# Packing two accumulation parts of the dense edge-count stage into one PSUM bank

A Trainium2 kernel in Tile, reviewed for correctness before it was run.

## The reference

~~~python
import numpy as np
import jax
import jax.numpy as jnp
def _softmax(x, axis=-1):
    return jax.nn.softmax(x, axis=axis)
def _gelu(x):
    return jax.nn.gelu(x, approximate=True)
def _silu(x):
    return jax.nn.silu(x)
def _sigmoid(x):
    return jax.nn.sigmoid(x)
def _layernorm(x, axis=-1, eps=1e-05):
    m = jnp.mean(x, axis=axis, keepdims=True)
    v = jnp.var(x, axis=axis, keepdims=True)
    return (x - m) / jnp.sqrt(v + eps)
def _scatter_add(tgt, idx, src, axis=0):
    return tgt.at[idx].add(src)
def _segment_sum(src, seg, n):
    return jax.ops.segment_sum(src, seg, n)
kernel_name = 'mk_gnn_resnorm_d1_gnn_r8_608c05'
def setup_inputs(seed: int=0):
    np.random.seed(seed)
    _w = jnp.asarray
    def _rec_inputs():
        import jax
        import jax.numpy as jnp
        _gk = jax.random.key(seed)
        x = -0.0002928 + 1 * jax.random.normal(jax.random.fold_in(_gk, 1), (6250, 256), jnp.float32)
        src = jax.random.randint(jax.random.fold_in(_gk, 2), (200000,), 0, 6250, jnp.int32)
        dst = jnp.minimum((6250 * jax.random.uniform(jax.random.fold_in(_gk, 3), (200000,)) ** 2.0).astype(jnp.int32), 49999)
        _o = jnp.argsort(dst, stable=True)
        src = src[_o]
        dst = dst[_o]
        return (x, src, dst)
    x, src, dst = _rec_inputs()
    def _L0_gnn_setup():
        import jax, jax.numpy as jnp
        import numpy as np
        N_NODES = 2048
        N_EDGES = 32768
        D_IN = 256
        D = 256
        H = 512
        E = 64
        TOP_K = 2
        CAP = 1024
        BN_EPS = 1e-05
        def _moe_ff(x, Wg, bg, w1, b1, w2, b2):
            N = x.shape[0]
            logits = x @ Wg + bg
            vals, idx = jax.lax.top_k(logits, TOP_K)
            gates = jax.nn.softmax(vals, axis=-1)
            e_flat = idx.reshape(-1)
            g_flat = gates.reshape(-1)
            tok = jnp.arange(N * TOP_K) // TOP_K
            order = jnp.argsort(e_flat)
            e_s, tok_s, g_s = (e_flat[order], tok[order], g_flat[order])
            counts = jnp.bincount(e_flat, length=E)
            offs = jnp.concatenate([jnp.zeros((1,), counts.dtype), jnp.cumsum(counts)[:-1]])
            rank = jnp.arange(N * TOP_K) - offs[e_s]
            valid = rank < CAP
            slot = jnp.where(valid, e_s * CAP + rank, E * CAP)
            buf = jnp.zeros((E * CAP + 1, D), x.dtype).at[slot].set(x[tok_s])
            h = buf[:E * CAP].reshape(E, CAP, D)
            h1 = jax.nn.gelu(jnp.einsum('ecd,edh->ech', h, w1) + b1[:, None, :], approximate=False)
            h2 = jnp.einsum('ech,ehd->ecd', h1, w2) + b2[:, None, :]
            out_buf = h2.reshape(E * CAP, D)
            y_s = jnp.where(valid[:, None], out_buf[jnp.minimum(slot, E * CAP - 1)], 0.0)
            return jnp.zeros((N, D), x.dtype).at[tok_s].add(g_s[:, None] * y_s)
        def _forward(feats, W_gc, b_gc, W_res, b_res, Wg, bg, w1, b1, w2, b2, gamma, beta, src, dst):
            n = feats.shape[0]
            ones = jnp.ones((src.shape[0],), feats.dtype)
            deg_out = jnp.clip(jax.ops.segment_sum(ones, src, num_segments=n), 1.0)
            deg_in = jnp.clip(jax.ops.segment_sum(ones, dst, num_segments=n), 1.0)
            h = feats * jax.lax.rsqrt(deg_out)[:, None]
            m = jax.ops.segment_sum(h[src], dst, num_segments=n) * jax.lax.rsqrt(deg_in)[:, None]
            gc = m @ W_gc + b_gc
            x = gc + (feats @ W_res + b_res)
            core = _moe_ff(x, Wg, bg, w1, b1, w2, b2)
            y = x + core
            mean = jnp.mean(y, axis=0)
            var = jnp.mean((y - mean) ** 2, axis=0)
            return (y - mean) * jax.lax.rsqrt(var + BN_EPS) * gamma + beta
        key = jax.random.key(seed)
        ks = jax.random.split(key, 16)
        s = lambda d: 1.0 / np.sqrt(d)
        inp = {'feats': jax.random.normal(ks[0], (N_NODES, D_IN), jnp.float32), 'W_gc': jax.random.normal(ks[1], (D_IN, D), jnp.float32) * s(D_IN), 'b_gc': jnp.zeros((D,), jnp.float32), 'W_res': jax.random.normal(ks[2], (D_IN, D), jnp.float32) * s(D_IN), 'b_res': jnp.zeros((D,), jnp.float32), 'Wg': jax.random.normal(ks[3], (D, E), jnp.float32) * s(D), 'bg': jnp.zeros((E,), jnp.float32), 'w1': jax.random.normal(ks[4], (E, D, H), jnp.float32) * s(D), 'b1': jnp.zeros((E, H), jnp.float32), 'w2': jax.random.normal(ks[5], (E, H, D), jnp.float32) * s(H), 'b2': jnp.zeros((E, D), jnp.float32), 'gamma': jnp.ones((D,), jnp.float32), 'beta': jnp.zeros((D,), jnp.float32), 'src': jax.random.randint(ks[6], (N_EDGES,), 0, N_NODES), 'dst': jax.random.randint(ks[7], (N_EDGES,), 0, N_NODES)}
        return inp
    _L0_gnn_all = _L0_gnn_setup()
    _L0_gnn_in = {k: v for k, v in _L0_gnn_all.items() if k in ('W_gc', 'b_gc', 'W_res', 'b_res', 'Wg', 'bg', 'w1', 'b1', 'w2', 'b2', 'gamma', 'beta')}
    del _L0_gnn_all
    return {'x': x, 'src': src, 'dst': dst, 'L0_gnn_W_gc': _L0_gnn_in['W_gc'], 'L0_gnn_b_gc': _L0_gnn_in['b_gc'], 'L0_gnn_W_res': _L0_gnn_in['W_res'], 'L0_gnn_b_res': _L0_gnn_in['b_res'], 'L0_gnn_Wg': _L0_gnn_in['Wg'], 'L0_gnn_bg': _L0_gnn_in['bg'], 'L0_gnn_w1': _L0_gnn_in['w1'], 'L0_gnn_b1': _L0_gnn_in['b1'], 'L0_gnn_w2': _L0_gnn_in['w2'], 'L0_gnn_b2': _L0_gnn_in['b2'], 'L0_gnn_gamma': _L0_gnn_in['gamma'], 'L0_gnn_beta': _L0_gnn_in['beta']}
def reference(x, src, dst, L0_gnn_W_gc, L0_gnn_b_gc, L0_gnn_W_res, L0_gnn_b_res, L0_gnn_Wg, L0_gnn_bg, L0_gnn_w1, L0_gnn_b1, L0_gnn_w2, L0_gnn_b2, L0_gnn_gamma, L0_gnn_beta):
    import jax
    import jax.numpy as jnp
    def _L0_gnn_ref(feats, W_gc, b_gc, W_res, b_res, Wg, bg, w1, b1, w2, b2, gamma, beta, src, dst):
        import jax, jax.numpy as jnp
        import numpy as np
        N_NODES = 2048
        N_EDGES = 32768
        D_IN = 256
        D = 256
        H = 512
        E = 64
        TOP_K = 2
        CAP = 1024
        BN_EPS = 1e-05
        def _moe_ff(x, Wg, bg, w1, b1, w2, b2):
            N = x.shape[0]
            logits = x @ Wg + bg
            vals, idx = jax.lax.top_k(logits, TOP_K)
            gates = jax.nn.softmax(vals, axis=-1)
            e_flat = idx.reshape(-1)
            g_flat = gates.reshape(-1)
            tok = jnp.arange(N * TOP_K) // TOP_K
            order = jnp.argsort(e_flat)
            e_s, tok_s, g_s = (e_flat[order], tok[order], g_flat[order])
            counts = jnp.bincount(e_flat, length=E)
            offs = jnp.concatenate([jnp.zeros((1,), counts.dtype), jnp.cumsum(counts)[:-1]])
            rank = jnp.arange(N * TOP_K) - offs[e_s]
            valid = rank < CAP
            slot = jnp.where(valid, e_s * CAP + rank, E * CAP)
            buf = jnp.zeros((E * CAP + 1, D), x.dtype).at[slot].set(x[tok_s])
            h = buf[:E * CAP].reshape(E, CAP, D)
            h1 = jax.nn.gelu(jnp.einsum('ecd,edh->ech', h, w1) + b1[:, None, :], approximate=False)
            h2 = jnp.einsum('ech,ehd->ecd', h1, w2) + b2[:, None, :]
            out_buf = h2.reshape(E * CAP, D)
            y_s = jnp.where(valid[:, None], out_buf[jnp.minimum(slot, E * CAP - 1)], 0.0)
            return jnp.zeros((N, D), x.dtype).at[tok_s].add(g_s[:, None] * y_s)
        def _forward(feats, W_gc, b_gc, W_res, b_res, Wg, bg, w1, b1, w2, b2, gamma, beta, src, dst):
            n = feats.shape[0]
            ones = jnp.ones((src.shape[0],), feats.dtype)
            deg_out = jnp.clip(jax.ops.segment_sum(ones, src, num_segments=n), 1.0)
            deg_in = jnp.clip(jax.ops.segment_sum(ones, dst, num_segments=n), 1.0)
            h = feats * jax.lax.rsqrt(deg_out)[:, None]
            m = jax.ops.segment_sum(h[src], dst, num_segments=n) * jax.lax.rsqrt(deg_in)[:, None]
            gc = m @ W_gc + b_gc
            x = gc + (feats @ W_res + b_res)
            core = _moe_ff(x, Wg, bg, w1, b1, w2, b2)
            y = x + core
            mean = jnp.mean(y, axis=0)
            var = jnp.mean((y - mean) ** 2, axis=0)
            return (y - mean) * jax.lax.rsqrt(var + BN_EPS) * gamma + beta
        return _forward(feats, W_gc, b_gc, W_res, b_res, Wg, bg, w1, b1, w2, b2, gamma, beta, src, dst)
    x = _layernorm(x + _L0_gnn_ref(x, L0_gnn_W_gc, L0_gnn_b_gc, L0_gnn_W_res, L0_gnn_b_res, L0_gnn_Wg, L0_gnn_bg, L0_gnn_w1, L0_gnn_b1, L0_gnn_w2, L0_gnn_b2, L0_gnn_gamma, L0_gnn_beta, src, dst), axis=-1)
    return x
_drawn_inputs = setup_inputs
def setup_inputs(seed=0):
    import zlib
    import numpy as np
    out = dict(_drawn_inputs(seed))
    spreads = {'L0_gnn_b_gc': (0.0, 0.1),
     'L0_gnn_b_res': (0.0, 0.1),
     'L0_gnn_bg': (0.0, 0.1),
     'L0_gnn_b1': (0.0, 0.1),
     'L0_gnn_b2': (0.0, 0.1),
     'L0_gnn_gamma': (1.0, 0.2),
     'L0_gnn_beta': (0.0, 0.1)}
    factors = {}
    for name, (base, spread) in spreads.items():
        noise = np.random.default_rng([zlib.crc32(name.encode()), seed]).standard_normal(out[name].shape)
        drawn = base * np.exp(spread * noise) if base else spread * noise
        out[name] = jnp.asarray(drawn.astype(out[name].dtype))
    for name, factor in factors.items():
        out[name] = (out[name] * factor).astype(out[name].dtype)
    return out
~~~

## The kernel before

This version passed the check below.

Parts that the change does not touch are left out, as marked.

~~~python
from contextlib import ExitStack
import concourse.bass as bass
import concourse.tile as tile
from concourse import mybir
from concourse.bass import ds
from concourse.masks import make_identity
from concourse._compat import with_exitstack
F32 = mybir.dt.float32
F32R = mybir.dt.float32r
BF16 = mybir.dt.bfloat16
FP16 = mybir.dt.float16
I32 = mybir.dt.int32
U32 = mybir.dt.uint32
AF = mybir.ActivationFunctionType
ALU = mybir.AluOpType
AX = mybir.AxisListType
PSUM = bass.MemoryType.PSUM
DRAM = bass.MemoryType.DRAM
DVE_E = mybir.EngineType.DVE
SP_E = mybir.EngineType.SP
PE_E = mybir.EngineType.PE
ACT_E = mybir.EngineType.Activation
N = 6250
TP = 125
NT = N // TP
D = 256
H = 512
E = 64
CAP = 1024
BN_EPS = 1e-5
LN_EPS = 1e-5
NE = 200000
NGR = 1568
NGU = -(-NE // 128)
WIN = 128
ACW = N + WIN
PAD = 16384
FAR = float(1 << 20)
BIG = 1024.0
EXACT = 2048.0
MAGIC = 12582912.0
LEAD = 76.0
PAIRS = 8
MARGIN = 48
SIZES = ((1, 416), (2, 400), (3, 368), (5, 352), (7, 320), (10, 288), (12, 272), (17, 256), (21, 240), (25, 224), (31, 208), (34, 192), (40, 176), (45, 160), (46, 144), (50, 128), (63, 112), (64, 80))
FIRST = max(s for r, s in SIZES)
MOST = -(-FIRST // 128)
HAVE = [max(r for r, s in SIZES if s > 128 * k) for k in range(1, MOST)]
ENDS = [r + sum(min(r, h) for h in HAVE) for r in HAVE]
COLS = E + sum(HAVE)
FULL = CAP // 128
MOSTU = 2047.0
AHEAD = 4
EARLY = 4
OPENING = 40
def _place(r):
    return r + sum(min(r, h) for h in HAVE), 1 + sum(r < h for h in HAVE), next(s for a, s in SIZES if r < a)
SYNCED = mybir.DependencyInfo(mybir.DependencyClass.Sync, mybir.DependencyReason.DATA)
def _node(g):
    return N * min(1.0, g * 128 / NE) ** 2
def _plan():
# ... lines 62 to 67 left out
    def fits(g, k, w, n):
        return span(g + (n - 1) * k, k) <= w and spread(g, (n - 1) * k) + 1.0 + w <= WIN
    def cost(k, w, n):
        return max(12.6 + n * k * (0.021 + w * 0.0208), 5.0 + n * (0.2 + w * 0.03), 4.0 + n * (0.18 + k * (0.09 + w * 0.035)))
# ... lines 72 to 91 left out
    while g < NGU:
        k = 1
        while g + k < NGU and span(g, k + 1) <= WIN:
            k += 1
        gather.append((g, k))
        g += k
    return dense, gather, pe
DENSE, GATHER, DENSE_PE = _plan()
GD = GATHER[0][0]
ND = len(DENSE)
WMAX = max(c[2] for c in DENSE)
NPM = -(-max(c[3] for c in DENSE) // 8) * 8
NC = ND + len(GATHER)
LG = -(-GD // 32) * 32
LANES = 18
BELOW = [max(0, int(_node(c[0]) - MARGIN) // TP) for c in DENSE]
ABOVE = [NT] + [-(-int(_node(c[0]) + WIN + MARGIN) // TP) for c in GATHER[:-1]]
LOW = [b * TP for b in BELOW] + [0] * len(GATHER)
HIGH = [N] * ND + [a * TP - WIN for a in ABOVE[1:]] + [N]
@with_exitstack
def gnn_moe_kernel(ctx, tc, x_in, src, dst, bases, nexts, firsts, parts, lasts, W_gc, b_gc, W_res, b_res, Wg, bg, w1, b1, w2, b2,
                   gamma, beta, out):
    nc = tc.nc
    V, S, G, T = nc.vector, nc.scalar, nc.gpsimd, nc.tensor
# ... lines 116 to 130 left out
    dram = ctx.enter_context(tc.tile_pool(name="dram", bufs=1, space=DRAM))
    h_dram = dram.tile([N + 1, 2 * D], F32, name="h_dram")
    z_dram = dram.tile([ACW, D + 2], F32, name="z_dram")
    r_dram = dram.tile([N, D], F32, name="r_dram")
    x_dram = dram.tile([N, D], F32, name="x_dram")
    mis_dram = dram.tile([128, NGR], F32, name="mis_dram")
    y_dram = dram.tile([2 * N + 128 * COLS, D], F32, name="y_dram")
    const = ctx.enter_context(tc.tile_pool(name="const", bufs=1))
    ident = const.tile([128, 128], F32, name="ident")
    make_identity(nc, ident)
    iota_f = const.tile([128, 128], F32, name="iota_f")
    G.iota(iota_f, pattern=[[1, 128]], base=0, channel_multiplier=0,
           allow_small_or_imprecise_dtypes=True)
    iota_h = const.tile([128, NT * WMAX, 2], FP16, name="iota_h")
# ... lines 145 to 148 left out
    iota_2 = const.tile([128, 128, 2], BF16, name="iota_2")
    V.tensor_copy(iota_2, iota_f[:, :, None].to_broadcast([128, 128, 2]))
    pidx = const.tile([128, 1], F32, name="pidx")
    G.iota(pidx, pattern=[[0, 1]], base=0, channel_multiplier=1,
           allow_small_or_imprecise_dtypes=True)
    top = const.tile([TP, NT, 2], F32, name="top")
    topi = const.tile([TP, NT, 2], U32, name="topi")
    bsum = const.tile([128, 2], F32, name="bsum")
    wgate = const.tile([128, 2, E], F32, name="wgate")
    bgate = const.tile([TP, E], F32, name="bgate")
    with tc.tile_pool(name="edges", bufs=1) as ep, ExitStack() as later:
        srcg = ep.tile([128, NGR - GD], I32, name="srcg")
        nc.scalar.dma_start(out=srcg, in_=src[:, GD:])
        key = ep.tile([128, GD + GD % 2], FP16, name="key")
        keyg = ep.tile([128, NGR - GD], FP16, name="keyg")
        lo_b = ep.tile([128, LG], BF16, name="lo_b")
        okc = ep.tile([128, ND], F32, name="okc")
        places = ep.tile([ND, NPM], I32, name="places")
        base_i = ep.tile([1, NC], I32, name="base_i")
        step_i = ep.tile([1, ND], I32, name="step_i")
        shift = ep.tile([128, NC + 1], F32, name="shift")
        okd = ep.tile([128, 1], F32, name="okd")
        s_out = ep.tile([TP, NT], F32, name="s_out")
        some = ep.tile([1, 1], I32, name="some")
        redo = ep.tile([1, 1], I32, name="redo")
# ... lines 174 to 188 left out
        hrow = ep.tile([TP, NT, 2 * D + 2], F32R, name="hrow")
        manual = later.enter_context(ExitStack())
        manual.enter_context(tc.manual_schedule())
        nmis = ep.tile([128, 3], F32, name="nmis")
        held_by = nmis[:, 2:3]
        off_place = ep.tile([1, 1], F32, name="off_place")
        with tc.tile_pool(name="late", bufs=1) as lp, tc.tile_pool(name="both", bufs=2) as bp, \
                tc.tile_pool(name="deg", bufs=1) as dp, tc.tile_pool(name="hot", bufs=2) as hp, \
                tc.tile_pool(name="ld", bufs=2) as ld, \
                tc.tile_pool(name="ps_deg", bufs=1, space=PSUM) as ps_deg, \
                tc.tile_pool(name="ps_a", bufs=2, space=PSUM) as ps_a:
            ones = dp.tile([128, max(NC, NPM)], F32, name="ones")
            V.memset(ones, 1.0)
            following = lp.tile([128, NGR], F32, name="following", tag="dst")
            hi = lp.tile([128, NGR], F32, name="hi", tag="b")
            zeros = lp.tile([128, D + 2], F32, name="zeros")
            unfit = lp.tile([128, GD], FP16, name="unfit")
            fit = lp.tile([128, NGR - GD], FP16, name="fit")
            kd = dp.tile([128, GD], FP16, name="kd")
            kc = dp.tile([128, GD], FP16, name="kc")
            past = dp.tile([128, NGR - GD], FP16, name="past")
            srcf = dp.tile([128, NGR], F32, name="srcf")
            HEAD = 128
            srci = dp.tile([128, HEAD], I32, name="srci")
            nc.sync.dma_start(out=srci, in_=src[:, :HEAD])
            G.dma_start(out=srcf[:, HEAD:], in_=src[:, HEAD:])
            first = dp.tile([128, NC], F32, name="first")
            G.dma_start(out=first, in_=firsts.to_broadcast([128, NC]))
            base = dp.tile([128, GD], F32, name="base")
            G.dma_start(out=base, in_=bases.to_broadcast([128, GD]))
            V.memset(key[:, GD - 1:], 0.0)
            part = dp.tile([128, 2, ND], F32, name="part")
# ... lines 221 to 224 left out
            def load(t):
                if t < NT and t % 2 == 0:
                    state[t] = ld.tile([TP, 2, D], F32, name="f", bufs=3)
                    node_dma(nc.sync, True, state[t], node_rows(x_in, t, 2))
            wcat = dp.tile([128, 2, 2 * D], F32, name="wcat")
# ... lines 230 to 234 left out
            wide = dp.tile([128, GD], FP16, name="wide")
            upmost = dp.tile([128, GD], FP16, name="upmost")
            rows_w = dp.tile([128, 2, ND], F32, name="rows_w")
# ... lines 238 to 245 left out
            pos = dp.tile([128, ND], F32, name="pos")
            away = dp.tile([128, 3, ND], F32, name="away")
            bad = dp.tile([128, 1], F32, name="bad")
# ... lines 249 to 252 left out
            bres = dp.tile([128, 2], F32, name="bres")
            limits = dp.tile([1, 2, NC], F32, name="limits")
            for k, values in enumerate((LOW, HIGH)):
                c = 0
                while c < NC:
                    m = 1
                    while c + m < NC and values[c + m] == values[c]:
                        m += 1
                    G.memset(limits[:, k, c:c + m], float(values[c]))
                    c += m
            hi_b = dp.tile([128, NGR], BF16, name="hi_b")
            lo_t = dp.tile([128, NGR - LG], BF16, name="lo_t")
            row_b = dp.tile([128, NGR], BF16, name="row_b")
            col_b = dp.tile([128, NGR], BF16, name="col_b")
# ... lines 267 to 279 left out
            fold = dp.tile([128, 2, TP], F32, name="fold")
            half = dp.tile([128, 1], F32, name="half")
# ... lines 282 to 287 left out
            run = dp.tile([128, NC], F32, name="run")
            neg = dp.tile([128, NC], F32, name="neg")
            stepf = dp.tile([1, ND], F32, name="stepf")
            risen = dp.tile([ND, NPM], F32, name="risen")
# ... lines 292 to 318 left out
            def placed():
# ... lines 320 to 322 left out
                pp = ps_a.tile([ND, 128], F32, name="pp", tag="pt")
# ... lines 324 to 326 left out
            CG = 32
            degp = ps_deg.tile([128, 2 * NT], F32, name="degp")
            def turned(t):
                pt = ps_a.tile([128, 2, TP], F32, name="pt")
# ... lines 331 to 333 left out
                state["fT", t] = ld.tile([128, 2, TP], F32, name="fT")
                S.copy(state["fT", t], pt)
            def project(t):
                pr = ps_a.tile([TP, 2 * D], F32, name="pr")
                for k in range(2):
                    T.matmul(pr, state["fT", t][:, k, :], wcat[:, k, :], start=(k == 0), stop=(k == 1))
                if t % 2 == 0:
                    state["hx"] = bp.tile([TP, 2, 2 * D], F32, name="hx")
# ... lines 342 to 346 left out
            dstf = lp.tile([128, NGR], F32, name="dstf", tag="dst")
            mf = lp.tile([128, NGR], F32, name="mf", tag="b")
# ... lines 349 to 362 left out
            YR = 2 * N // 128
# ... lines 364 to 367 left out
            for i in range(NGR // CG):
                c0 = i * CG
                hot_row = hp.tile([128, CG // 2, 64, 2], BF16, name="hot_row")
                hot_pairs(hot_row, row_b, c0, CG, 64)
                hot_col = hp.tile([128, CG // 2, 2 * NT, 2], BF16, name="hot_col")
# ... lines 373 to 388 left out
                if i == 10:
                    pg = ps_a.tile([TP, E], F32, name="pg", tag="pt")
# ... lines 391 to 409 left out
                if i == 6:
                    for k in range(2):
                        nc.scalar.dma_start(out=h_dram[N:N + 1, k * D:(k + 1) * D], in_=zeros[0:1, :D])
                    nc.scalar.dma_start(out=z_dram[6272:ACW, :], in_=zeros[:ACW - 6272, :])
                if i % 6 == 0 and 6 <= i <= 42:
                    r = i // 6 * 7
                    nc.scalar.dma_start(out=z_dram[0:6272, :].rearrange("(p r) d -> p r d", p=128)[:, r - 7:r, :],
# ... lines 417 to 424 left out
            dsb = dp.tile([128, D], F32, name="dsb", tag="some")[:, :2 * NT]
            V.tensor_copy(dsb, degp)
            pd = ps_a.tile([TP, NT], F32, name="pd", tag="pt")
# ... lines 428 to 432 left out
            dmax = dp.tile([TP, 1], F32, name="dmax")
# ... lines 434 to 444 left out
            pdm = ps_a.tile([128, TP], F32, name="pdm", tag="pt")
# ... lines 446 to 452 left out
        with tc.tile_pool(name="xs", bufs=1) as xs, tc.tile_pool(name="hotg", bufs=2) as hg, \
                tc.tile_pool(name="res", bufs=1) as rsp, tc.tile_pool(name="rows", bufs=1) as rp, \
                tc.tile_pool(name="hotc", bufs=2) as hc, tc.tile_pool(name="cnt", bufs=1) as cp, \
                tc.tile_pool(name="ps_c", bufs=5, space=PSUM) as ps_c, \
                tc.tile_pool(name="ps_s", bufs=1, space=PSUM) as ps_s, \
                tc.tile_pool(name="ps_g", bufs=1, space=PSUM) as ps_g:
            counts = [cp.tile([128, NT, WIN], F32R, name=f"counts{i}") for i in range(2)]
# ... lines 460 to 462 left out
            NR = 8
            ring = []
            for i in range(NR):
                r = rp.tile([128, 2 * D + 2], F32R, name=f"r{i}")
# ... lines 467 to 475 left out
            def rows_of(col, name):
                to = rsp.tile([WIN, WIN], F32, name=name)
# ... lines 478 to 485 left out
            banks = [ps_s.tile([128, 512], F32, name=f"sm{i}") for i in range(2)]
# ... lines 487 to 495 left out
            def left_edges():
# ... lines 497 to 501 left out
                spare = xs.tile([TP, 2], F32, name="s_in")
# ... lines 503 to 511 left out
            KB = 4
            hots, los = {}, {}
            def lo_of(q):
                if q * PAIRS < GD:
                    los[q] = hc.tile([128, PAIRS // 2, 128, 2], BF16, name="lo")
                    hot_pairs(los[q], lo_b, q * PAIRS, PAIRS, 128)
            def hot_of(q):
# ... lines 519 to 523 left out
                hot = hc.tile([128, n * m], BF16, name="hotk", bufs=KB, padded_shape=[128, NT * LANES])
# ... lines 525 to 529 left out
            def count(g):
                c, j, i = groups[g]
                g0, k, w, n = DENSE[c]
                if i == 0:
                    live["pc"] = ps_c.tile([128, 512], F32, name="pc")
                r = g % PAIRS
                pc = live["pc"][:, :NT * w]
                T.matmul(pc, los[g // PAIRS][:, r // 2, :, r % 2], hots.pop(g), start=(i == 0),
                         stop=(i == k - 1))
                if i == k - 1:
# ... lines 540 to 543 left out
                    carried(1)
                    at, pc = live["at"][j % 8], pc.rearrange("p (t w) -> p t w", w=w)
                    if j == 0:
                        live["adds"], live["carry"], live["puts"] = [], [], []
                    if c == 0 and j == 0:
                        live["puts"].append(S.copy(counts[0][:, :, :w], pc).ins)
                    else:
                        if j == 0:
                            step = nc.values_load(step_i[0:1, c:c + 1], engines=(DVE_E,), min_val=0, max_val=WIN - 1,
                                                  skip_runtime_bounds_check_because="clipped to the window")
                            put = S.copy(counts[c % 2][:, :, 1:w], pc[:, :, 1:])
                            to, had = counts[c % 2][:, :, 0:1], counts[(c - 1) % 2][:, :, ds(step, 1)]
                        else:
                            put = S.copy(counts[c % 2][:, :, 1:][:, :, ds(at, w - 1)], pc[:, :, 1:])
                            to = had = counts[c % 2][:, :, ds(at, 1)]
                        for a in live["adds"]:
                            tc.declare_no_dep(put.ins, a, reason="other columns of the window")
                        live["carry"].append((to, pc[:, :, 0:1], had, j))
                        live["puts"].append(put.ins)
                if g % PAIRS == 1:
                    lo_of(g // PAIRS + 1)
                if g == cuts[cut_of[g]][1] - 1:
                    hot_of(cut_of[g] + KB)
                if i == k - 1 and j == n - 1:
                    carried(0)
            def carried(but):
                while len(live["carry"]) > but:
                    to, more, had, j = live["carry"].pop(0)
                    add = V.tensor_tensor(to, more, f32(had), ALU.add).ins
                    tc.add_manual_dep(add, live["puts"][j].name, SYNCED, reason="its bank, and the column of the part in front")
# ... lines 574 to 576 left out
            def multiply(c, t):
# ... lines 578 to 580 left out
                if t == NT - 1:
                    res = rsp.tile([WIN, D + 2], F32, name="resd")
# ... lines 583 to 592 left out
            def x_load(rows_z, rows_r, n):
                z = xs.tile([TP, 2, D + 2], F32, name="z")
                xr = xs.tile([TP, 2, D], F32, name="xr2")
# ... lines 596 to 598 left out
            def x_make(z, xr, n, rows_x):
                s_in = xs.tile([TP, 2], F32, name="s_in")
# ... lines 601 to 611 left out
            def x_turn(bank, xr, n):
                for u in range(n):
                    for k in range(2):
                        T.transpose(bank[:, (2 * u + k) * TP:(2 * u + k + 1) * TP], xr[:, u, k * 128:(k + 1) * 128],
                                    ident[:TP, :TP])
                xT = xs.tile([128, 4 * TP], F32, name="xT", bufs=1)
                S.copy(xT[:, :2 * n * TP], bank[:, :2 * n * TP])
                return xT
            def x_logits(bank, xT, n):
                for u in range(n):
                    for k in range(2):
                        T.matmul(bank[:TP, u * E:(u + 1) * E], xT[:, (2 * u + k) * TP:(2 * u + k + 1) * TP],
                                 wgate[:, k, :], start=(k == 0), stop=(k == 1))
            def x_top(bank, n, to, toi):
                logit = xs.tile([TP, 2, E], F32, name="logit", bufs=1)
                best = xs.tile([TP, 2, 8], F32, name="best")
                besti = xs.tile([TP, 2, 8], U32, name="besti")
                def biased():
                    V.tensor_tensor(logit[:, :n, :], bank[:TP, :n * E].rearrange("p (t e) -> p t e", t=n),
                                    bgate[:, None, :].to_broadcast([TP, n, E]), ALU.add)
                def largest():
# ... lines 633 to 652 left out
            def x_step(c, t):
                bank = banks[(c + 1) % 2]
                twice = c >= ND - 2
                u = (t - 10) % 18 if twice else t - 10
                if u == 0 and "x" in live:
                    t0, z, xr = live["x"]
                    live["steps"] = x_make(z, xr, 2, node_rows(x_dram, t0, 2))
                if u in (0, 2, 4, 6) and live.get("steps"):
                    live["steps"].pop(0)()
                if u == 10:
                    now = live.pop("x", None)
                    if now:
                        live["xT"] = (now[0], x_turn(bank, now[2], 2))
                    if c and (c, t) != (ND - 1, 38):
                        x_next(c)
                if u == (13 if twice else 22) and "xT" in live:
                    x_logits(bank, live["xT"][1], 2)
                if u == (14 if twice else 26) and "xT" in live:
                    t0 = live.pop("xT")[0]
                    live["steps"] = x_top(bank, 2, top[:, t0:t0 + 2, :], topi[:, t0:t0 + 2, :])
                if u in ((14, 15, 16, 17) if twice else (26, 28, 30, 32)) and live.get("steps"):
                    live["steps"].pop(0)()
            def dense():
# ... lines 676 to 691 left out
                for c in range(ND):
# ... lines 693 to 699 left out
                    for t in range(NT):
                        for g in todo.get(t, []):
                            yield us, lambda g=g: count(g)
                        if c == 0 and t % 2 == 0 and made_of < NT:
                            yield 1.0, lambda t=made_of: halves(t)
                            made_of += 2
                            if made_of > NT:
                                yield 0.0, lambda: first_rows()
                        if c == 0 and t == 45:
                            yield 0.0, lambda: left_edges()
                        yield 0.24, lambda c=c, t=t: multiply(c, t)
# ... lines 711 to 715 left out
            HB = 4
            batch = {}
            def hot_rows(n):
# ... lines 719 to 722 left out
                hot = hg.tile([128, HB, WIN], F32R, name="hot")
# ... lines 724 to 727 left out
            def gather(n):
                i, g = rows[n]
                g0, k = GATHER[i]
                if g == g0:
                    live["pg"] = ps_g.tile([WIN, D + 2], F32, name="pg")
# ... lines 733 to 735 left out
                top = i == len(GATHER) - 1
                add_rows(live["pg"], ring[n % NR], hot, g == g0, top and g == g0 + k - 1)
                if n + NR < len(rows):
                    fetch(ring[n % NR], srcg[:, rows[n + NR][1] - GD:rows[n + NR][1] - GD + 1])
                if g == g0 and not top:
                    live["overg"] = rows_of(ND + i + 1, "overg")
                if g == g0 + k - 1:
                    if not top:
                        T.matmul(live["pg"], live["overg"], ends_met["gather"], start=False, stop=True)
                    res = rsp.tile([WIN, D + 2], F32, name="resg")
# ... lines 746 to 754 left out
            for us, run in work:
                run()
                now += us
                while n < len(rows) and now > LEAD + n * every:
                    gather(n)
                    n += 1
# ... lines 761 to 766 left out
            ge = later.enter_context(tc.tile_pool(name="gen", bufs=1))
# ... lines 768 to 770 left out
            with tc.For_i(0, n_groups, 1) as gi:
                ends = ge.tile([128, 2], F32, name="ends")
# ... lines 773 to 777 left out
                unfit = ge.tile([128, 1], F32, name="unfit")
# ... lines 779 to 784 left out
                sidx = ge.tile([128, 1], I32, name="sidx")
                nc.sync.dma_start(out=sidx, in_=src[:, ds(gi, 1)])
                pe = ps_c.tile([128, 2, 128], F32, name="pe", tag="pc", padded_shape=[128, 2, 256])
                for k in range(2):
                    T.transpose(pe[:, k, :], ends[:, k:k + 1].to_broadcast([128, 128]), ident)
                low = ge.tile([128, 2], F32, name="low")
                V.tensor_reduce(low[:, 0:1], pe[:, 0, :], AX.X, ALU.min)
                V.tensor_reduce(low[:, 1:2], pe[:, 1, :], AX.X, ALU.max)
                num = ge.tile([128, 1], F32, name="num")
# ... lines 794 to 796 left out
                numi = ge.tile([1, 1], I32, name="numi")
                V.tensor_copy(numi, num[0:1, :])
                start = ge.tile([128, 1], F32, name="start")
# ... lines 800 to 802 left out
                with tc.For_i(0, n_win, 1):
                    at = ge.tile([128, 1], F32, name="at")
                    V.tensor_sub(at, ends[:, 0:1], start)
                    zi = ge.tile([128, 1], I32, name="zi")
                    V.tensor_scalar(zi, pidx, start, None, op0=ALU.add)
                    pg = ps_g.tile([WIN, D + 2], F32, name="pg")
                    fetch(ring[0], sidx)
                    hot = hg.tile([128, WIN], F32R, name="hot_e", tag="hot", padded_shape=[128, HB * WIN])
                    V.tensor_scalar(hot, iota_f, at, None, op0=ALU.is_equal)
                    add_rows(pg, ring[0], hot, True, True)
                    res = rsp.tile([WIN, D + 2], F32, name="res_e", tag="resg")
# ... lines 814 to 816 left out
            with tc.For_i(0, NT, 1) as ti:
# ... lines 818 to 823 left out
                most = ge.tile([TP, 1, 2], F32, name="most")
                mosti = ge.tile([TP, 1, 2], U32, name="mosti")
# ... lines 826 to 831 left out
    ones = ctx.enter_context(tc.tile_pool(name="onepool", bufs=1)).tile([128, 128], F32, name="ones")
    V.memset(ones, 1.0)
    b1T = ctx.enter_context(tc.tile_pool(name="b1pool", bufs=1)).tile([128, 4, E], F32, name="b1T")
    xpool = ctx.enter_context(tc.tile_pool(name="xpool", bufs=1))
    x = xpool.tile([TP, NT, D], F32, name="x")
    rpool = ctx.enter_context(tc.tile_pool(name="route", bufs=1))
    ids = rpool.tile([128, COLS], I32, name="ids")
    dest = rpool.tile([128, COLS], I32, name="dest")
    gates = rpool.tile([TP, 2, NT], F32, name="gates")
    c0 = rpool.tile([TP, D], F32, name="c0")
    order = rpool.tile([1, E], I32, name="order")
    nleft = rpool.tile([1, 1], I32, name="nleft")
    tile_b = rpool.tile([TP, NT], BF16, name="tile_b")
    digit = rpool.tile([TP, 2], F32, name="digit")
    past = rpool.tile([TP, 2, NT], F32, name="past")
    blk = rpool.tile([TP, 2, NT], F32, name="blk")
    inb = rpool.tile([TP, 2, NT], BF16, name="inb")
    valid = rpool.tile([TP, 2, NT], F32, name="valid")
    first_of = rpool.tile([TP, E], F32, name="first_of")
    dump8 = rpool.tile([128, FULL], F32, name="dump8")
    rtp = tc.tile_pool(name="rt", bufs=1)
    rt = rtp.__enter__()
    ones_b = rt.tile([128, 128], BF16, name="ones_b")
    G.memset(ones_b, 1.0)
    upto_b = rt.tile([128, 128], BF16, name="upto_b")
    V.tensor_scalar(upto_b, iota_f, pidx, -1.0, op0=ALU.is_gt, op1=ALU.add)
    ta, tb = left_over
    NB = tb - ta
    NA = NT - NB
    spans = [(a, b, o) for a, b, o in ((0, ta, 0), (tb, NT, ta), (ta, tb, NA)) if a < b]
    going = [rt.tile([TP, E, n], BF16, name=f"going{k}") for k, n in enumerate((NA, NB))]
# ... lines 863 to 869 left out
    dump = rt.tile([128, COLS], F32, name="dump")
# ... lines 871 to 878 left out
    lower = rt.tile([E, E], F32, name="lower")
    G.tensor_scalar(lower, iota_f[:E, :E], pidx[:E], None, op0=ALU.is_lt)
    number = rt.tile([E, 128], F32, name="number")
    G.tensor_copy(number, pidx[:E].to_broadcast([E, 128]))
    falls = rt.tile([E, 2, len(SIZES)], F32, name="falls")
# ... lines 884 to 886 left out
    unit_h = rt.tile([TP, TP], FP16, name="unit_h")
    S.copy(unit_h, ident[:TP, :TP])
    high = rt.tile([TP, 1], F32, name="high")
    G.memset(high, MOSTU)
    with tc.tile_pool(name="xw", bufs=1) as xw, tc.tile_pool(name="xl", bufs=3) as xl, \
            tc.tile_pool(name="xt", bufs=4) as xt, \
            tc.tile_pool(name="ps_x", bufs=3, space=PSUM) as ps_x:
        b1row = xw.tile([E, H], F32, name="b1row")
        turned = {}
        ex = rt.tile([TP, 2, NT], F32, name="ex")
        exb = rt.tile([TP, 2, NT], BF16, name="exb")
        pick = [[rt.tile([TP, E, n], BF16, name=f"pick{j}{k}") for j in range(2)] for k, n in enumerate((NA, NB))]
        both = [rt.tile([TP, E, n], BF16, name=f"both{k}") for k, n in enumerate((NA, NB))]
        incl = [rt.tile([TP, E, n], BF16, name=f"incl{k}") for k, n in enumerate((NA, NB))]
# ... lines 901 to 914 left out
        def turn(t):
            pt = ps_x.tile([128, 2, TP], F32, name="ptx")
            for k in range(2):
                T.transpose(pt[:, k, :], x[:, t, k * 128:(k + 1) * 128], ident[:TP, :TP])
            turned[t] = xt.tile([128, 2, TP], F32, name="xT")
# ... lines 920 to 924 left out
        p0 = ps_x.tile([TP, D], F32, name="p0", bufs=1)
        assert tb - ta <= 8
        turned["pl"] = ps_x.tile([TP, tb - ta, E], F32, name="pl")
        with tc.manual_schedule():
            sums = {}
            for t0 in range(ta, tb, 2):
                n = min(2, tb - t0)
                z = xl.tile([TP, 2, D + 2], F32, name="z")
# ... lines 933 to 939 left out
            for t0, z in sums.items():
                n = min(2, tb - t0)
                s_in = xl.tile([TP, 2], F32, name="s_in")
# ... lines 943 to 954 left out
            logit = xt.tile([TP, tb - ta, E], F32, name="logit")
            V.tensor_tensor(logit, turned["pl"], bgate[:, None, :].to_broadcast([TP, tb - ta, E]), ALU.add)
            best = xt.tile([TP, tb - ta, 8], F32, name="best")
            besti = xt.tile([TP, tb - ta, 8], U32, name="besti")
# ... lines 959 to 971 left out
        for k in range(4):
            pb = ps_x.tile([128, E], F32, name="pb", tag="pl")
            T.transpose(pb, b1row[:, k * 128:(k + 1) * 128], ident[:E, :E])
            S.copy(b1T[:, k, :], pb)
    with tc.using_default_side("right"):
        wp = ctx.enter_context(tc.tile_pool(name="wt", bufs=3))
        gx = ctx.enter_context(tc.tile_pool(name="gx", bufs=8))
# ... lines 979 to 984 left out
    def first_weights(at):
        er = nc.values_load(at, engines=(SP_E, DVE_E), min_val=0, max_val=E - 1,
                            skip_runtime_bounds_check_because="an expert")
        w1s = wp.tile([128, 2, H], F32, name="w1s")
        in_order(nc.sync.dma_start(out=w1s, in_=w1v[ds(er, 1)].rearrange("o p k h -> (o p) k h")))
        b1c = gx.tile([128, 4], F32, name="b1c", bufs=4)
        V.tensor_copy(b1c, b1T[:, :, ds(er, 1)].rearrange("p c o -> p (c o)"))
        return w1s, b1c
    def second_weights(at):
        er = nc.values_load(at, engines=(SP_E,), min_val=0, max_val=E - 1,
                            skip_runtime_bounds_check_because="an expert")
        w2s = wp.tile([128, 4, D], F32, name="w2s")
        b2s = wp.tile([128, D], F32, name="b2s")
# ... lines 998 to 1003 left out
    g2 = rt.tile([TP, NT], F32, name="g2")
    V.tensor_sub(g2, top[:, :, 1], top[:, :, 0])
    S.activation(g2, g2, AF.Exp)
    g1 = rt.tile([TP, NT], F32, name="g1")
# ... lines 1008 to 1011 left out
    EC = 10
    rank = rt.tile([TP, 2, NT], F32, name="rank")
    with tc.tile_pool(name="ps_r", bufs=1, space=PSUM) as ps_r, tc.manual_schedule(engines={PE_E}):
        cps = ps_r.tile([128, 3, E], F32, name="cps")
        for k, n in enumerate((NA, NB)):
            T.matmul(cps[:TP, 0, :], ones_b[:TP, :TP], incl[k][:, :, n - 1], start=(k == 0), stop=(k == 1))
        def ranks(k, e0, n):
            m = (NA, NB)[k]
            rk = ps_r.tile([TP, n, m], F32, name="rk", bufs=5, padded_shape=[TP, 512 // m, m])
# ... lines 1021 to 1025 left out
            S.activation(under[k][:, e0:e0 + n, :], rk, AF.Relu, scale=-1.0, bias=high)
        assert NA * EC <= 512 and NB * E <= 512
        parts = [(1, 0, E)] + [(0, e0, min(EC, E - e0)) for e0 in range(0, E, EC)]
        under = [rt.tile([TP, E, n], FP16, name=f"under{k}") for k, n in enumerate((NA, NB))]
        for a in parts[:5]:
            ranks(*a)
        cnt = rt.tile([TP, E], F32, name="cnt")
        V.tensor_copy(cnt, cps[:TP, 0, :])
        scr = rt.tile([TP, E], F32, name="scr")
        own = rt.tile([E, 1], F32, name="own")
        V.scalar_tensor_tensor(scr[:E], cnt[:E], 1.0, ident[:E, :E], op0=ALU.mult, op1=ALU.mult, accum_out=own)
        more_of = rt.tile([E, 1], F32, name="more_of")
        V.scalar_tensor_tensor(scr[:E], cnt[:E], own, ones[:E, :E], op0=ALU.is_gt, op1=ALU.mult, accum_out=more_of)
        place = rt.tile([E, 1], F32, name="place")
        V.scalar_tensor_tensor(scr[:E], cnt[:E], own, lower, op0=ALU.is_equal, op1=ALU.mult, accum_out=place)
        V.tensor_add(place, place, more_of)
        first_b = rt.tile([E, 1], F32, name="first_b")
# ... lines 1043 to 1045 left out
        at_place = rt.tile([E, E], F32, name="at_place")
        V.tensor_scalar(at_place, iota_f[:E, :E], place, None, op0=ALU.is_equal)
        T.matmul(cps[:, 2, :], number, at_place, start=True, stop=True)
        place_b = rt.tile([TP, E, 2], FP16, name="place_b")
# ... lines 1050 to 1053 left out
        tmp = [rt.tile([TP, E, 2, NT], FP16, name=f"tmp{i}") for i in range(2)]
        acc = [ps_r.tile([TP, 2, NT], F32, name=f"acc{i}") for i in range(2)]
# ... lines 1056 to 1068 left out
        slots_of = rt.tile([E, 1], F32, name="slots_of")
        V.scalar_tensor_tensor(scr[:E, :len(SIZES)], falls[:, 0, :], place, falls[:, 1, :], op0=ALU.is_gt,
                               op1=ALU.mult, accum_out=slots_of)
        over = rt.tile([E, 1], F32, name="over")
# ... lines 1073 to 1082 left out
    lack = rt.tile([TP, 2, NT], F32, name="lack")
    for k, c in enumerate(ENDS):
        V.scalar_tensor_tensor(lack, past, float(c), lack if k else blk, op0=ALU.is_ge, op1=ALU.add)
    col = rt.tile([TP, 2, NT], F32, name="col")
    V.scalar_tensor_tensor(col, past, 1.0, blk, op0=ALU.add, op1=ALU.add)
    V.scalar_tensor_tensor(col, lack, float(MOST), col, op0=ALU.is_lt, op1=ALU.mult)
    blk_b = rt.tile([TP, 2, NT], BF16, name="blk_b")
    V.tensor_scalar(blk_b, col, -1.0, None, op0=ALU.add)
    V.tensor_scalar(valid, rank, float(CAP), None, op0=ALU.is_lt)
    TB = 10
    def table(pool, id_t, id_p, blk_b, n):
        for t0 in range(0, NT, TB):
            for j in range(2):
                shape = [TP, TB // 2, 128, 2]
                q = pool.tile(shape, BF16, name="q")
                V.tensor_tensor(q, inb[:, j, t0:t0 + TB].rearrange("p (c r) -> p c r", r=2)[:, :, None, :]
                                .to_broadcast(shape), iota_2[:TP, None, :, :].to_broadcast(shape), ALU.is_equal)
                q_p = pool.tile(shape, BF16, name="q_p")
                S.activation(q_p, q, AF.Copy, scale=digit[:, j:j + 1])
                q_t = pool.tile(shape, BF16, name="q_t")
# ... lines 1103 to 1105 left out
                cols = pool.tile(shape, BF16, name="cols")
                V.tensor_tensor(cols, blk_b[:, j, t0:t0 + TB].rearrange("p (c r) -> p c r", r=2)[:, :, None, :]
                                .to_broadcast(shape), iota_2[:TP, None, :n, :].to_broadcast(shape), ALU.is_equal)
                for i in range(TB):
                    t = t0 + i
                    edge = dict(start=(t == 0 and j == 0), stop=(t == NT - 1 and j == 1))
                    T.matmul(id_t, q_t[:, i // 2, :, i % 2], cols[:, i // 2, :, i % 2], **edge)
                    T.matmul(id_p, q_p[:, i // 2, :, i % 2], cols[:, i // 2, :, i % 2], **edge)
    def tokens(pool, id_t, id_p, dump, n, ids, dest):
        idp = pool.tile([128, n], F32, name="idp")
        S.copy(idp, id_p)
        idf = pool.tile([128, n], F32, name="idf")
# ... lines 1118 to 1123 left out
    with tc.tile_pool(name="rt2", bufs=2) as rt2, \
            tc.tile_pool(name="ps_id", bufs=1, space=PSUM) as ps_id, \
            tc.tile_pool(name="ps_l", bufs=1, space=PSUM) as ps_l:
        id_t = ps_id.tile([128, COLS], F32, name="id_t")
        id_p = ps_id.tile([128, COLS], F32, name="id_p")
# ... lines 1129 to 1132 left out
        pn = ps_l.tile([128, 1], F32, name="pn")
# ... lines 1134 to 1136 left out
    fpool = ctx.enter_context(tc.tile_pool(name="fpool", bufs=1))
    fb = fpool.tile([TP, NT, D], F32, name="fb")
    gam = fpool.tile([TP, D], F32, name="gam")
    nc.scalar.dma_start(out=gam, in_=bcast_rows(gamma, TP))
    bet = fpool.tile([TP, D], F32, name="bet")
    nc.scalar.dma_start(out=bet, in_=bcast_rows(beta, TP))
    with tc.tile_pool(name="ex", bufs=2) as xp, \
            tc.tile_pool(name="ps_t", bufs=1, space=PSUM) as ps_t, \
            tc.tile_pool(name="ps_h", bufs=4, space=PSUM) as ps_h, \
            tc.tile_pool(name="ps_y", bufs=2, space=PSUM) as ps_y:
        written = []
        def free_of_last(w):
# ... lines 1149 to 1151 left out
            if n > AHEAD and not last:
                for u in written[-AHEAD:-1]:
                    tc.declare_no_dep(w, u, reason="different rows of y_dram")
                tc.add_manual_dep(w, written[-AHEAD - 1].name, SYNCED, reason="the fourth write before")
            if last:
                for u in written[-AHEAD - 1:-1]:
                    tc.add_manual_dep(w, u.name, SYNCED, reason="all writes before")
# ... lines 1159 to 1163 left out
        def rows_in(idc, m, static=True):
            xgs = []
            for k, at in enumerate(idc):
                n = min(128, m - k * 128)
                xg = gx.tile([128, D], F32, name="xg")
# ... lines 1169 to 1172 left out
        def turned_in(xgs, m):
            pt = ps_t.tile([128, 2, 512], F32, name="pte")
# ... lines 1175 to 1178 left out
            xgT = xp.tile([128, 2, FIRST], F32, name="xgT")
# ... lines 1180 to 1182 left out
        def first_layer(w1s, b1_e, xgT, m):
            hT = xp.tile([128, 4, FIRST], F32, name="hT")
            def piece(c):
                ph = ps_h.tile([128, FIRST], F32, name="ph")
# ... lines 1187 to 1191 left out
        def second_layer(w2s, b2s, hT, to, m, static):
            def block(k):
                n = min(128, m - k * 128)
                py = ps_y.tile([128, D], F32, name="py")
# ... lines 1196 to 1198 left out
                ys = xp.tile([128, D], F32, name="ys", bufs=6)
                V.tensor_add(ys[:n], py[:n], b2s[:n])
                w = kept(k == 0 and static)(out=y_dram[:, :],
                                         out_offset=bass.IndirectOffsetOnAxis(ap=to[k][:n], axis=0),
                                         in_=ys[:n], in_offset=None)
# ... lines 1204 to 1216 left out
        def slotted():
# ... lines 1218 to 1220 left out
            for e in range(-1, E):
# ... lines 1222 to 1233 left out
                if e + 2 < E:
                    xgTs.append(turned_in(rows[e + 2], slots_of_turn[e + 2]))
                if e % 4 == 0 and e < NT:
                    xs = x[:, e:min(e + 4, NT), :]
                    V.tensor_tensor(xs, xs, c0[:, None, :].to_broadcast([TP, min(4, NT - e), D]), ALU.subtract)
                for k in range(4):
                    for run in second[k:k + 1] + first[2 + k:3 + k]:
                        run()
                if e % 4 == 1 and e > 4 and e // 4 * 4 - 4 < NT:
                    t0 = e // 4 * 4 - 4
                    n = min(4, NT - t0)
# ... lines 1245 to 1263 left out
        with tc.For_i(0, n_left, 1), tc.tile_pool(name="all", bufs=1) as ap:
            with tc.For_i(0, E, 1) as r:
                mine = ap.tile([TP, 2, NT], F32, name="mine")
# ... lines 1267 to 1269 left out
                mine_b = ap.tile([TP, 2, NT], BF16, name="mine_b")
                V.tensor_scalar(mine_b, mine, -1.0, None, op0=ALU.add)
                id_t = ps_h.tile([128, FIRST], F32, name="id_h", tag="ph")[:, :FULL]
                id_p = ps_y.tile([128, D], F32, name="id_y", tag="py")[:, :FULL]
                table(ap, id_t, id_p, mine_b, FULL)
                ids8 = ap.tile([128, FULL], I32, name="ids8")
                dest8 = ap.tile([128, FULL], I32, name="dest8")
                tokens(ap, id_t, id_p, dump8, FULL, ids8, dest8)
                with tc.For_i(0, FULL, 1) as i:
                    idc = xp.tile([128, 1], I32, name="idc")
                    V.tensor_copy(idc, ids8[:, ds(i, 1)])
                    to = xp.tile([128, 1], I32, name="toc")
# ... lines 1282 to 1284 left out
    with tc.tile_pool(name="fin", bufs=1) as fp, tc.tile_pool(name="gat", bufs=8) as gp, \
            tc.tile_pool(name="fl", bufs=2) as fl, \
            tc.tile_pool(name="ps_f", bufs=4, space=PSUM) as ps_f, \
            tc.tile_pool(name="ps_m", bufs=1, space=PSUM) as ps_m, tc.manual_schedule():
        negs = fp.tile([1, TP], F32, name="negs")
        V.memset(negs, -1.0)
        eps = fp.tile([TP, 2], F32, name="eps")
        V.memset(eps, LN_EPS)
        S.activation(eps[:, 1:2], eps[:, 0:1], AF.Sqrt)
        pm = ps_m.tile([TP, D], F32, name="pm")
        pv = ps_m.tile([TP, D], F32, name="pv")
        for t0 in range(0, NT, 2):
            yr = gp.tile([TP, 2, 2, D], F32, name="yr")
# ... lines 1298 to 1302 left out
            sq = fl.tile([TP, 2, D], F32, name="sq", bufs=4)
# ... lines 1304 to 1308 left out
        mean = fp.tile([TP, D], F32, name="mean")
        V.tensor_scalar(mean, pm, 1.0 / N, None, op0=ALU.mult)
        msq = fp.tile([TP, D], F32, name="msq")
        V.tensor_mul(msq, mean, mean)
        scale = fp.tile([TP, D], F32, name="scale")
# ... lines 1314 to 1318 left out
        less = fp.tile([TP, D], F32, name="less")
# ... lines 1320 to 1326 left out
        BY_PE = 2
        def shifted(t0, n):
            if n < 5:
                return
            pf = ps_f.tile([TP, BY_PE, D], F32, name="pf")
# ... lines 1332 to 1340 left out
        def sums(t0, n):
            lm = fl.tile([TP, 5], F32, name="lm", bufs=3)
            for t in range(n):
                f = part["pf", t0][:, t - n + BY_PE, :] if n == 5 and t >= n - BY_PE else fb[:, t0 + t, :]
                V.scalar_tensor_tensor(x[:, t0 + t, :], x[:, t0 + t, :], 1.0, f, op0=ALU.mult,
                                       op1=ALU.add, accum_out=lm[:, t:t + 1])
            V.tensor_scalar(lm[:, :n], lm[:, :n], -1.0 / D, None, op0=ALU.mult)
            part[t0] = lm
        def squares(t0, n):
            ssq = fl.tile([TP, 5], F32, name="ssq", bufs=3)
            for t in range(n):
                sq = fl.tile([TP, D], F32, name="sq2")
# ... lines 1353 to 1356 left out
        def rows_out(t0, n):
# ... lines 1358 to 1360 left out
            o = fl.tile([TP, 5, D], F32, name="o")
# ... lines 1362 to 1377 left out
_INS = ["x", "src", "dst"] + ["L0_gnn_" + n for n in (
    "W_gc", "b_gc", "W_res", "b_res", "Wg", "bg", "w1", "b1", "w2", "b2", "gamma", "beta")]
def kernel(**inputs):
# ... lines 1381 to 1387 left out
    def put(name, a):
        arrays[f"in_{name}_dram"] = a
        args.append(nc.dram_tensor(f"in_{name}_dram", a.shape, _mybir.dt.from_np(a.dtype), kind="ExternalInput").ap())
# ... lines 1391 to 1415 left out
    out = nc.dram_tensor("out_0_dram", (N, D), F32, kind="ExternalOutput").ap()
# ... lines 1417 to 1421 left out
~~~

## The change

The dense stage counts edges with chains of one-hot matmuls, one chain per part of a window, and until now each part took a whole 2 KiB PSUM bank. When a part needs at most 256 fp32 columns (`NT * w <= 256`), an odd part now takes the upper half of the bank that the even part before it opened. This halves the `ps_c` slots that narrow windows use. The matmuls, copies and carry adds are otherwise unchanged.

~~~diff
--- before.py
+++ after.py
@@ -529,10 +529,12 @@
                     hots[g] = hot[:, (g - e) // 2, :, (g - e) % 2]
             def count(g):
                 c, j, i = groups[g]
                 g0, k, w, n = DENSE[c]
-                if i == 0:
-                    live["pc"] = ps_c.tile([128, 512], F32, name="pc")
+                if i == 0 and NT * w <= 256 and j % 2:
+                    live["pc"] = live["bank"][:, 256:]
+                elif i == 0:
+                    live["pc"] = live["bank"] = ps_c.tile([128, 512], F32, name="pc")
                 r = g % PAIRS
                 pc = live["pc"][:, :NT * w]
                 T.matmul(pc, los[g // PAIRS][:, r // 2, :, r % 2], hots.pop(g), start=(i == 0),
                          stop=(i == k - 1))
~~~

## The check

The check is the build for the chip, then a run in the instruction-level simulator with its race detector on. The run must end, and the outputs must be finite and agree with the reference within bounds. The ways it can end:

A. it passes
B. a data race: two accesses to the same memory (SBUF, PSUM or DRAM) that nothing orders, a PSUM bank conflict among them
C. a semaphore race: a wait that different increments can meet, or an increment or clear that is not ordered with a wait and can change what the wait sees
D. deadlock or hang: instructions wait on each other for ever, whether the build finds the cycle, the simulator stops, or the run times out
E. NaN or inf turns up in an output or on the way
F. wrong values: finite, but they differ from the reference by more than the check allows
G. a read of memory that was never written or still holds another tile's data, or an access out of bounds
H. the build refuses the kernel: no space, an operand or instruction that the hardware rules do not allow, or a check of the builder such as low-precision accumulation
I. the chip stops the program with an error

## The review, before the run

**When the new path runs.** `NT` is 50, so `NT * w <= 256` means `w <= 5`. Early groups advance very few nodes: `_node(g)` is about 0.00256·g², so `_node(50)` is about 6. Narrow windows with several parts are therefore likely among the first entries of `DENSE`. `_plan` is mostly hidden. If it never chose such a window, the change would do nothing.

**Shapes and lifetime: safe.** `live["bank"][:, 256:]` has 256 columns, and `[:, :NT * w]` fits in them. `w` is constant within a `c`, and `j = 0` always opens a fresh tile, so an odd part never meets an old bank. Part `j` ends with `stop=(i == k - 1)` before part `j+1` starts.

**Written bits: safe.** The odd part's `start=True` clears the bits of the whole bank × quadrant but not the data (the Trainium skill, "PSUM — Partial Sum Buffer"). The even part never accumulates again, so its sums stay readable. `x_logits` already runs two consecutive groups in one bank.

**PE against readers: safe if bank tracking applies.** Part `j+1`'s matmuls touch the bank that `put` j reads. Tile orders same-bank pairs within one tile, so PE waits for that copy. This costs time but closes no cycle: `put` j needs only matmuls already issued.

**Slots: safe.** There are five `ps_c` slots. A shared bank lives until the add of part `j+1`, which is issued at the end of part `j+3` or in `carried(0)`. Pairing lowers the number of live banks, so no deadlock follows.

**ACT copy against DVE add: the place to trust least.** Each part but the first of window 0 has two PSUM readers. `put = S.copy(... pc[:, :, 1:])` runs on ScalarE, and the delayed `V.tensor_tensor(to, more, f32(had), ALU.add)` reads `pc[:, :, 0:1]` on VectorE. `carried(1)` runs before the append, so the add of part `j` is issued at the end of part `j+2`, after `put` j+1.

The order between the readers is stated by hand: `tc.add_manual_dep(add, live["puts"][j].name, SYNCED, reason="its bank, and the column of the part in front")`. It names only the copy of the same part. That was complete while every part owned a bank.

Take a narrow window with parts 2 and 3 in one bank.
- Add 2 reads column 0 of each tile in the lower half. It waits for `put` 2.
- `put` 3 reads the upper half of the same bank, on all 128 partitions. It was issued before add 2.
- Nothing visible makes add 2 wait for `put` 3, or the reverse. Both become ready on the same event, the last matmul of part 3.

Automatic tracking might have ordered them, but this code switches it off between puts and adds. `tc.declare_no_dep(put.ins, a, reason="other columns of the window")` removes put-after-add edges. The three hidden lines after the manual dependency must fill `live["adds"]`, and very likely release the add from later puts in the same way. Otherwise the dynamic `ds(at, ...)` ranges on `counts` would make each add wait for the newest put, and the explicit edge to `puts[j]` would be pointless. `free_of_last` uses the same idiom: exemptions plus one named edge. Such an exemption removes the bank edge as well as the `counts` edge.

Disjoint columns do not help. The same skill page says that two engines on one bank × quadrant collide, reads against reads included. The final `carried(0)` has the same gap for add n-2 and `put` n-1 when n is even. Odd parts are safe: add 3 waits for `put` 3, and `put` 2 precedes that on ScalarE.

**No rescue from elsewhere.** DVE's other waits in this stage include those for PE's release of hot tiles and older banks. They give no reliable order against `put` j+1.

**Numerics and uninitialised reads: safe.** Every column that is read was written by its own part's chain, and values and dtypes are unchanged.

Chances: A 0.14, B 0.77, C 0.01, D 0.03, E 0.005, F 0.02, G 0.015, H 0.01, I 0.00.

Forecast: B.

## The result

The version failed with a data race.

~~~text
PsumBankConflict: PSUM bank conflict (core 0): DVE READ(pc_3084) and the earlier Activation READ(pc_3084) both use PSUM bank 1, partitions 0-31, and nothing orders them: the earlier instruction is Activation instruction #206 and engine DVE is only synchronized with Activation instructions through #205. Two engines may not access one 2048-byte PSUM bank within the same 32-partition quadrant at the same time, reads included and whether or not their bytes overlap (here partitions 0-127 on Activation and 0-127 on DVE): the bank is one single-ported RAM per partition and the hardware does not arbitrate. On trn2 the NEFF runs to completion and NRT reports TRAINIUM_NC_ERROR_TYPE_PSUM_COLLISION (NRT_EXEC_COMPLETED_WITH_ERR, code 1004), a colliding read can return corrupted data and a colliding Activation or DVE write is mostly dropped; measured for every pairing of a PE write, an Activation read or write and a DVE read or write in one block, clean across quadrants and across banks. Order the two with a semaphore wait, or put them on different banks. (neuron-cc's scheduler fences such pairs, in a pass concourse does not run; Tile serializes the accesses to each PSUM bank.)
Prior Instruction I-3122 : ACT TensorCopy wait:S[PE_49]>=1814 out=[dt.float32r@counts0_2897_set:R[Activation_tmp_31115][[6400, 128], [128, 50]]] in=[dt.float32@pc_3084_set+257:[[512, 128], [2, 50]]]  update:S[Activation_49]++1
Current Instruction I-3125 : DVE TensorTensor wait:S[DVE_49]>=211 out=[dt.float32r@counts0_2897_set:R[DVE_tmp_31127][[6400, 128], [128, 50]]] in=[dt.float32@pc_3084_set:[[512, 128], [2, 50]], dt.float32@counts0_2897_set:R[DVE_tmp_31127][[6400, 128], [128, 50]]] op=AluOpType.add  update:S[DVE_49]++1
~~~

## Why

**The fault.** The new lines put two parts of one window into one bank: `live["pc"] = live["bank"][:, 256:]` for an odd part, `live["pc"] = live["bank"] = ps_c.tile([128, 512], F32, name="pc")` for the even part before it. The ordering rule for the carry adds stayed as it was when each part owned a bank: `tc.add_manual_dep(add, live["puts"][j].name, SYNCED, reason="its bank, and the column of the part in front")`. It names the copy of the add's own part. The bank now has a second ScalarE reader, the odd part's copy, which no edge names for the even part's add.

**Reading the message.**
- The Activation input is `pc_3084_set+257:[[512, 128], [2, 50]]`. Offset 257 is 256 + 1, so this is `pc[:, :, 1:]` of an odd part. The step of 2 gives `w` = 2, and 50 is `NT`. 50 · 2 = 100 columns, so the new branch applies.
- The DVE input is `pc_3084_set` at offset 0 with the same step. This is `pc[:, :, 0:1]` of the even part in the lower half.
- The add's output and its `counts0` input use one register. That matches `to = had = counts[c % 2][:, :, ds(at, 1)]`, the branch for `j` > 0. So the add belongs to an even `j` of at least 2, in a window with even `c`, and the copy belongs to `j + 1`.

**Order of events.** `carried(1)` runs before the current part's copy and entry, so it leaves one older entry in the queue. The add of part `j` is therefore issued at the end of part `j + 2`, or by `carried(0)` at the end of the window. Either way the copy of part `j + 1` has already been issued. The add needs the copy of part `j`; the message says DVE is synchronized with Activation through #205, and the copy of part `j + 1` is #206. The add's only printed wait is on DVE's own semaphore. The two reads of bank 1 are thus unordered. The column ranges are disjoint, but that does not matter to the rule.

**Why Tile added no edge.** The message says that Tile serializes accesses to each PSUM bank, so something probably exempted this pair. The visible `tc.declare_no_dep(put.ins, a, reason="other columns of the window")` frees a later copy from earlier adds, while the pair here is a copy followed by an add. Lines 574 to 576, just after the manual edge in `carried`, are not printed; an exemption in the other direction there is likely but not shown.

**Repair, not run.** No repair is shown. The smallest one keeps the packing and gives the add the last copy of its bank:

- For a window with `NT * w <= 256`, use `live["puts"][min(j | 1, len(live["puts"]) - 1)]` in the manual edge, and leave that copy out of any exemption in the unprinted lines after it. One way is to put a sharing flag in the `live["carry"]` tuple.

By the time the add of an even part is issued, the odd part's copy is in `live["puts"]` whenever that part exists. The edge points from a ScalarE copy that is issued before the add, and the one such copy printed waits on PE alone, so it should close no cycle. Waiting for the odd copy also covers the even copy, which is earlier on ScalarE. If no exemption takes the edge away again, this would be a true ordering of the two reads. Restoring one whole bank per part is another cure; that form passed.

**Not settled.** The exact `c` and `j`; whether this add came from `carried(1)` or `carried(0)`; what the unprinted lines exempt; and whether another conflict follows, for instance between the add and the odd part's matmuls, since the run names only one.

## On a chip

Yes, if the two reads overlap in time: the Trainium skill's page "PSUM — Partial Sum Buffer" measured a ScalarE read against a VectorE read in one bank and quadrant, disjoint columns included, as raising `PSUM_COLLISION` (status 1004), with colliding reads mostly returning wrong data. The tool's message agrees on the error and says that a colliding read can return corrupted data. How often these two reads would meet in this kernel is not shown.

## The review in hindsight

The review forecast B and found the failing pair: the add of an even part against the copy of the odd part in the same bank. The deciding step was "It names only the copy of the same part. That was complete while every part owned a bank," joined with the observation that `carried(1)` delays the add until after the next copy. It also rightly refused to let disjoint columns or the read-read pairing clear the case.

One sentence is neither confirmed nor refuted by the run: "Both become ready on the same event, the last matmul of part 3." The add's manual edge names its own part's copy, and its only printed wait is on a DVE semaphore, while the Activation copy waits on PE. The add may still depend on that matmul through bank tracking, since a wait that DVE has already met is not printed again. Lack of order was enough; a common trigger was neither needed nor shown.

The step from the visible `declare_no_dep` to an exemption of this pair was an inference about unprinted lines, and the review said so. The run shows that the edge is missing, not which line removed it.

## What to carry to other kernels

When a change packs two results into one PSUM bank, list every engine that reads or writes either half and find the edge between each pair on different engines; disjoint columns and read-read pairs do not excuse a missing one. Hand-written edges such as a manual dependency on "its bank" were written for the old bank ownership, so recheck each of them when the ownership changes. Give most attention to delayed consumers, because a neighbour's access may already have been issued ahead of them.
